# A change to a kernel

A Trainium2 kernel in raw Bass. Each change is traced through the code before it is run; then its result is given, and at the end why.

## The inputs

From the reference program:

~~~python
kernel_name = 'mk_gps_d2_gnn_r8_1a3e74'
~~~

The reference program's inputs, by name, type and shape:

~~~text
x: float32 [6250, 256]
src: int32 [200000]
dst: int32 [200000]
edge_weight: float32 [200000]
L0_gnn_Wq: float32 [256, 25]
L0_gnn_bq: float32 [25]
L0_gnn_Wk: float32 [256, 25]
L0_gnn_bk: float32 [25]
L0_mix_Wqkv: float32 [768, 256]
L0_mix_ln1_g: float32 [256]
L0_mix_ln1_b: float32 [256]
L0_mix_W1: float32 [256, 256]
L0_mix_b1: float32 [256]
L0_mix_W2: float32 [256, 256]
L0_mix_b2: float32 [256]
L0_mix_ln2_g: float32 [256]
L0_mix_ln2_b: float32 [256]
L0_ffn_attention_mask: float32 [8, 1, 1, 512]
L0_ffn_wr: float32 [256, 1]
L0_ffn_br: float32 [1]
L0_ffn_w1: float32 [256, 1024]
L0_ffn_b1: float32 [1024]
L0_ffn_w2: float32 [1024, 256]
L0_ffn_b2: float32 [256]
L1_gnn_W: float32 [256, 256]
L1_gnn_b: float32 [256]
L1_mix_Wq: float32 [256, 256]
L1_mix_Wk: float32 [256, 256]
L1_mix_Wv: float32 [256, 256]
L1_mix_Wm: float32 [256, 256]
L1_mix_W1: float32 [512, 512]
L1_mix_W2: float32 [512, 256]
L1_mix_g1: float32 [256]
L1_mix_b1: float32 [256]
L1_mix_g2: float32 [256]
L1_mix_b2: float32 [256]
L1_ffn_Wr: float32 [256, 8]
L1_ffn_br: float32 [8]
L1_ffn_W1: float32 [8, 256, 512]
L1_ffn_b1: float32 [8, 512]
L1_ffn_W2: float32 [8, 512, 256]
L1_ffn_b2: float32 [8, 256]
L1_ffn_gamma: float32 [256]
L1_ffn_beta: float32 [256]
~~~

## The kernel

This version passes the check below. Parts that the changes do not touch are left out, as marked.

~~~python
import concourse.bass as bass
from concourse import mybir
from contextlib import ExitStack
import numpy as np
F32 = mybir.dt.float32
I32 = mybir.dt.int32
BF16 = mybir.dt.bfloat16
U16 = mybir.dt.uint16
ALU = mybir.AluOpType
ACT = mybir.ActivationFunctionType
AX = mybir.AxisListType
P = 128
N, D, E = 6250, 256, 200000
KF = D // P
B = 125
NB = N // B
CH = 2
NC = NB // CH
TOK = CH * B
SUB = 4
G = P * SUB
NG = -(-E // G)
EP = NG * G
EC = EP // P
NS = NG + NB - 1
RING = 8
LAG = 4
AHEAD = 6
RW = 3
SMALL = 25
HEADS, HD = 8, 32
HH = P // HD
LN_EPS, ATT_EPS = 1e-5, 1e-6
TOPK = N // 2 - 1
SLOT = 17
# ... lines 36 to 42 stand in the diff
    def __init__(self, eng, sem):
        self.eng, self.sem, self.base, self.n = eng, sem, 0, 0
    def __call__(self, ins):
        ins.then_inc(self.sem, 1)
        self.n += 1
        self.eng.wait_ge(self.sem, self.base + self.n)
    def mark(self, ins):
        ins.then_inc(self.sem, 1)
        self.n += 1
    def all(self):
        self.eng.wait_ge(self.sem, self.base + self.n)
def settle(pool, cell, settled, before):
    pool.wait_ge(settled, before)
    pool.tensor_tensor(cell, cell, cell, ALU.add).then_inc(settled, 1)
class loop:
    def __init__(self, eng, times, steps=None, per=0):
        self.eng, self.times, self.steps, self.per = eng, times, steps, per
    def __enter__(self):
        self.f = self.eng.Fori(0, self.times)
        t = self.f.__enter__()
        if self.steps:
            s = self.steps
            self.before = s.base + s.n
            s.base, s.n = self.before + t * self.per, 0
        return t
    def __exit__(self, *a):
        if self.steps and a[0] is None:
            s = self.steps
            assert s.n == self.per, (s.n, self.per)
            s.base, s.n = self.before + self.times * self.per, 0
        return self.f.__exit__(*a)
def gps_kernel(nc, A, out):
    ctx = ExitStack()
    phase_sems = []
    def sem(name):
        held = nc.semaphore(name)
        phase_sems.append((held, held.__enter__()))
        return phase_sems[-1][1]
    def pool_dma_sem(name):
        return ctx.enter_context(nc.semaphore(name))
    def end_phase():
        with nc.Block() as block:
            @block.sync
            def _(sp):
                for _, s in phase_sems:
                    sp.sem_clear(s)
        while phase_sems:
            phase_sems.pop()[0].__exit__(None, None, None)
    def sb(c, name, shape, dt=F32):
        return c.enter_context(nc.sbuf_tensor(name, shape, dt))
    def pb(c, name, shape=(P, 512), dt=F32):
        return c.enter_context(nc.psum_tensor(name, list(shape), dt))
    def one(ap):
        return ap.rearrange("p a n -> p (a n)")
    def rows(dram):
        return dram.rearrange("(b p) d -> p b d", p=B)
    table0 = nc.dram_tensor("table0", [N, D + SMALL], F32).ap()
    table1 = nc.dram_tensor("table1", [N, D], F32).ap()
    spill_rec = [nc.dram_tensor(f"spill_rec{i}", [P, EC, RW], F32).ap() for i in range(2)]
    spill_pos = [nc.dram_tensor(f"spill_pos{i}", [P, EC], I32).ap() for i in range(2)]
    rec_d = [nc.dram_tensor(f"records{i}", [EP, RW], F32).ap() for i in range(2)]
    with ctx:
        ident = sb(ctx, "ident", [P, P])
        ones = sb(ctx, "ones", [P, P])
        lower = sb(ctx, "lower", [P, P])
        iota_n = sb(ctx, "iota_n", [P, B])
        iota_p = sb(ctx, "iota_p", [P, 1])
        eps = sb(ctx, "eps", [P, 1])
        ident16 = sb(ctx, "ident16", [P, P], BF16)
        cell = sb(ctx, "cell", [1, 1], I32)
        slot_pos = sb(ctx, "slot_pos", [P, 2, SLOT], I32)
        slot_rec = sb(ctx, "slot_rec", [P, 2, SLOT, RW])
        sent = [pool_dma_sem(f"sent{h}") for h in range(2)]
        sent_unsorted = [pool_dma_sem(f"sent_unsorted{h}") for h in range(2)]
        step_blk = [sb(ctx, f"step_blk{i}", [1, NS], I32) for i in range(2)]
        step_grp = [sb(ctx, f"step_grp{i}", [1, NS], I32) for i in range(2)]
        first_step = [sb(ctx, f"first_step{i}", [1, NG + 1], I32) for i in range(2)]
        step_node = [sb(ctx, f"step_node{i}", [P, NS]) for i in range(2)]
        X = sb(ctx, "X", [B, NB, D])
        room = sb(ctx, "room", [P, NB, D])
# ... lines 123 to 140 left out
        def own_room(p, n, after=False):
# ... lines 142 to 148 left out
        class Places:
            def __init__(self, dve, steps, blk, base, pos, posi, first, n, origin, scratch):
                self.dve, self.st, self.n = dve, steps, n
                self.cols, self.at = slice(first, first + n), slice(first - origin, first - origin + n)
# ... lines 153 to 192 left out
        def sort_edges():
            names = ("dst", "src")
            with ExitStack() as c:
# ... lines 196 to 202 left out
                mv_first = Turns("head", HEAD_TURNS)
# ... lines 204 to 232 left out
                with nc.Block() as block:
                    @block.sync
                    def _(sp):
# ... lines 236 to 248 left out
                        mv_first.sp(sp, 0, HEAD_TURNS)
# ... lines 250 to 281 left out
                    def _(dve):
# ... lines 283 to 359 left out
                        with dve.If(dve.value_load(fallen[0:1, 0:1], min_val=0, max_val=EP) > 0):
                            st(dve.memset(scan[:, :], 1.0))
                            for first in range(0, EC, WIDE):
                                every = Places(dve, st, blkd, base_d, scan, blki, first, min(WIDE, EC - first), 0, scratch)
# ... lines 364 to 380 left out
                turns = EC // (2 * SLOT)
# ... lines 382 to 395 left out
        class Mover:
# ... lines 397 to 402 left out
            def sp(self, sp):
                m = SLOT
# ... lines 405 to 411 left out
            def pool(self, pool):
                m = SLOT
# ... lines 414 to 426 left out
        class Turns:
            def __init__(self, name, turns):
# ... lines 429 to 431 left out
                moved[0] += 2 * SLOT * turns
            def sp(self, sp, first, n):
                def turn(i):
                    for h in range(2):
                        at = self.at + first * 2 * SLOT + h * SLOT
                        cols = bass.ds(i * (2 * SLOT) + at, SLOT)
                        if not (isinstance(i, int) and self.at + first == 0):
                            sp.wait_ge(sent[h], i * (16 * SLOT) + 8 * (self.at + first * 2 * SLOT))
                        sp.dma_start(slot_rec[:, h, :, :], spill_rec[1][:, cols, :]).then_inc(self.filled[h], 16)
                        sp.dma_start(slot_pos[:, h, :], spill_pos[1][:, cols]).then_inc(self.filled[h], 16)
                if self.at + first == 0:
                    turn(0)
                    first, n = 1, n - 1
# ... lines 445 to 447 left out
            def pool(self, pool):
                with loop(pool, self.turns) as i:
                    for h in range(2):
                        pool.wait_ge(self.filled[h], i * 32 + 32)
                        settle(pool, cell[0:1, 0:1], self.settled, i * 2 + h)
                        for j in range(SLOT):
# ... lines 454 to 456 left out
                for h in range(2):
                    pool.wait_ge(sent[h], 8 * (self.at + 2 * SLOT * self.turns))
        class Rsqrt:
# ... lines 460 to 466 left out
            def moments(self, dve, st, first, rows_of):
                for b in range(CH):
                    st.mark(dve.bn_stats(self.stats[:, first + b, :], rows_of[b]))
                st.all()
                for b in range(CH):
                    st.mark(dve.bn_aggr(self.mv[:, first + b, :], self.stats[:, first + b, :]))
# ... lines 473 to 534 left out
        def first_layer(edge, turns, batches):
            with ExitStack() as c:
# ... lines 537 to 567 left out
                with nc.Block() as block:
                    @block.sync
                    def _(sp):
                        done = 0
                        for i, (first, n, before) in enumerate(batches):
# ... lines 573 to 576 left out
                            sp.dma_start(spill_pos[1][:, first:first + n], posi[:, first:first + n]).then_inc(spilled, 16)
# ... lines 578 to 677 left out
                    def _(act):
# ... lines 679 to 700 left out
                        for k in range(NC):
# ... lines 702 to 716 left out
                            act.activation(edge["kT"][:, k * CH:(k + 1) * CH, :], psKT[0:SMALL, 0:TOK].rearrange("p (b n) -> p b n", b=CH),
# ... lines 718 to 750 left out
                    def _(dve):
# ... lines 752 to 776 left out
                        places = [Places(dve, steps, blkf, base, pos, posi, first, n, 0, scratch) for first, n, _ in batches]
# ... lines 778 to 794 left out
                        st.mark(dve.tensor_reduce(edge["m"][:, :], k_all[:, :, :], AX.X, ALU.add))
                        st.mark(dve.memset(edge["l"][:, :], 1.0))
# ... lines 797 to 843 left out
        def second_layer(edge_l, turns, batches):
            BITS = 16
            with ExitStack() as c:
# ... lines 847 to 932 left out
                with nc.Block() as block:
                    @block.sync
                    def _(sp):
                        done = 0
                        for i, (first, n, before) in enumerate(batches):
# ... lines 938 to 941 left out
                            sp.dma_start(spill_pos[1][:, first:first + n], posi[:, first - first_col:first - first_col + n]).then_inc(stored, 16)
# ... lines 943 to 1178 left out
                    def _(dve):
# ... lines 1180 to 1259 left out
                        for first, n, _ in batches:
                            p = Places(dve, steps, blkf, base, pos, posi, first, n, first_col, scratch)
# ... lines 1262 to 1405 left out
        def transposed(c, name, srcs):
# ... lines 1407 to 1423 left out
            def pe_chunks(pe, first, second):
                def chunk(k, end):
                    pe.wait_ge(xT_done, k * n_src + n_src)
                    first(k)
# ... lines 1428 to 1448 left out
        def mlp(name, srcs, experts, width, func, per, final, setup=None, extra=(), store=None):
            nk, nf = KF * len(srcs), width // P
            with ExitStack() as c:
# ... lines 1452 to 1466 left out
                with nc.Block() as block:
# ... lines 1468 to 1480 left out
                    def _(pe):
                        pe.wait_ge(loaded, n_loads)
                        def first(k):
# ... lines 1484 to 1501 left out
                        pe_chunks(pe, first, second)
# ... lines 1503 to 1593 left out
        def edge_softmax(edge):
            name, W = "gat", D + SMALL
            kT, m, l = edge["kT"], edge["m"], edge["l"]
# ... lines 1597 to 1851 left out
                lg, ex, rw, sc, top = (sb(c, f"{name}_{x}", [1, n_e]) for x in ("lg", "ex", "rw", "sc", "top"))
                mx, sm = sb(c, name + "_mx", [1, 1]), sb(c, name + "_sm", [1, 1])
                ps, ps2, ps3 = pb(c, name + "_ps"), pb(c, name + "_ps2"), pb(c, name + "_ps3")
                loaded, own, col_done, mean_mm, mT_done, lg_mm, to_exp, exp_done, w_done, w_mm = (
                    sem(f"{name}_{x}") for x in ("loaded", "own", "col", "mean_mm", "mT", "lg_mm", "to_exp", "exp", "w", "w_mm"))
                with nc.Block() as block:
                    @block.sync
                    def _(sp):
                        sp.dma_start(wr[:, :, :], A["L1_ffn_Wr"]).then_inc(loaded, 16)
                        sp.dma_start(br[:, :], A["L1_ffn_br"]).then_inc(loaded, 16)
                    @block.tensor
                    def _(pe):
                        pe.wait_ge(col_done, 1)
                        for f in range(KF):
                            last = pe.matmul(ps[:, f:f + 1], colsum[:, f * P:(f + 1) * P], ones[0:B, 0:1], start=True, stop=True)
                        last.then_inc(mean_mm, 1)
                        pe.wait_ge(mT_done, 1)
                        pe.wait_ge(loaded, 32)
                        for f in range(KF):
                            last = pe.matmul(ps2[0:1, 0:n_e], mT[:, f:f + 1], wr[:, f, :], start=(f == 0), stop=(f == KF - 1))
                        last.then_inc(lg_mm, 1)
                        pe.wait_ge(w_done, 1)
                        pe.matmul(ps3[0:B, 0:2], ones[0:1, 0:B], lg[:, 0:2], start=True, stop=True).then_inc(w_mm, 1)
                    @block.scalar
                    def _(act):
                        for i in range(3):
                            act.wait_ge(to_exp, i + 1)
                            k = n_e if i < 2 else 2
                            act.activation(ex[:, 0:k], lg[:, 0:k], ACT.Exp).then_inc(exp_done, 1)
                    @block.vector
                    def _(dve):
                        st = Steps(dve, own)
                        dve.tensor_reduce(colsum[:, :], XN[0:B, :, :].rearrange("p b d -> p d b"), AX.X, ALU.add).then_inc(col_done, 1)
                        dve.wait_ge(mean_mm, 1)
                        dve.tensor_scalar(mT[:, :], ps[:, 0:KF], 1.0 / N, None, ALU.mult).then_inc(mT_done, 1)
                        dve.wait_ge(lg_mm, 1)
                        dve.wait_ge(loaded, 32)
                        st(dve.tensor_tensor(lg[:, :], ps2[0:1, 0:n_e], br[:, :], ALU.add))
                        def softmax(i, k, dst):
                            st(dve.tensor_reduce(mx[:, :], lg[:, 0:k], AX.X, ALU.max))
                            dve.tensor_scalar(lg[:, 0:k], lg[:, 0:k], mx[:, 0:1], None, ALU.subtract).then_inc(to_exp, 1)
                            dve.wait_ge(exp_done, i + 1)
                            st(dve.tensor_reduce(sm[:, :], ex[:, 0:k], AX.X, ALU.add))
                            st(dve.reciprocal(sm[:, :], sm[:, :]))
                            st(dve.tensor_scalar(dst, ex[:, 0:k], sm[:, 0:1], None, ALU.mult))
                        softmax(0, n_e, rw[:, :])
                        st(dve.tensor_scalar(sc[:, :], rw[:, :], float(N), cap, ALU.mult, ALU.max))
                        st(dve.reciprocal(sc[:, :], sc[:, :]))
                        st(dve.tensor_scalar(sc[:, :], sc[:, :], cap, None, ALU.mult))
                        st(dve.tensor_tensor(lg[:, :], rw[:, :], sc[:, :], ALU.mult))
                        softmax(1, n_e, rw[:, :])
                        st(dve.max(top[:, :], rw[:, :]))
                        st(dve.max_index(topi[:, :], top[:, :], rw[:, :]))
                        st(dve.tensor_copy(lg[:, 0:2], top[:, 0:2]))
                        softmax(2, 2, rw[:, 0:2])
                        dve.tensor_copy(lg[:, 0:2], rw[:, 0:2]).then_inc(w_done, 1)
                        dve.wait_ge(w_mm, 1)
                        dve.tensor_copy(topw[:, :], ps3[0:B, 0:2])
        sort_edges()
        end_phase()
        XN = sb(ctx, "XN", [P, NB, D])
        def blk(k, b):
            return bass.ds(k * CH + b, 1)
        def scaled(dve, st, norm, dst, src_of, gain, offset, freed=None):
            for b in range(CH):
                last = dve.scalar_tensor_tensor(dst[:, b, :], src_of(b), norm.mean(b), gain[:, :], ALU.subtract, ALU.mult)
                if b < CH - 1 or freed is None:
                    st.mark(last)
            if freed is not None:
                last.then_inc(freed[0], 1)
                dve.wait_ge(freed[0], freed[1])
            st.all()
            for b in range(CH):
                st.mark(dve.scalar_tensor_tensor(dst[:, b, :], dst[:, b, :], norm.rstd(b), offset[:, :], ALU.mult, ALU.add))
            st.all()
        edge = {"m": sb(ctx, "edge_m", [B, NB]), "l": sb(ctx, "edge_l", [B, NB])}
        with ExitStack() as c0:
            edge["kT"] = sb(c0, "edge_kT", [SMALL, NB, B])
            first_layer(edge, FIRST_TURNS, [(HEAD_COLS, 408, HEAD_COLS // (2 * SLOT) - HEAD_TURNS), (HEAD_COLS + 408, 204, 16)])
            end_phase()
            edge_softmax(edge)
            end_phase()
        left = EC // (2 * SLOT) - HEAD_TURNS - FIRST_TURNS
        second_layer(edge["l"], left, [(782, 238, 10), (1020, 544, 17)])
        end_phase()
        assert moved[0] == EC, moved
        edge_sums()
        end_phase()
        layer_norm("ln_h", X, XN)
        end_phase()
        topi = sb(ctx, "topi", [1, 8], mybir.dt.uint32)
        topw = sb(ctx, "topw", [B, 2])
        route_experts(topi, topw)
        end_phase()
        bb = sb(ctx, "expert_bias", [B, D])
        held = {}
        def expert(name, shape):
            def load(sp, e):
                if e not in held:
                    held[e] = sp.value_load(topi[0:1, e:e + 1], min_val=0, max_val=7)
                return shape(A[name][bass.ds(held[e], 1)])
            return load
        def both_biases(dve, st, b2, held):
            st(dve.tensor_scalar(bb[:, :], b2[0][:, :], topw[:, 0:1], None, ALU.mult))
            st(dve.scalar_tensor_tensor(bb[:, :], b2[1][:, :], topw[:, 1:2], bb[:, :], ALU.mult, ALU.add))
        def mixed(dve, st, k, ys, b2, tmp, fin, norm, held):
            st(dve.scalar_tensor_tensor(tmp[:, :, :], ys[0], topw[:, 0:1], XN[0:B, bass.ds(k * CH, CH), :], ALU.mult, ALU.add))
            dve.scalar_tensor_tensor(tmp[:, :, :], ys[1], topw[:, 1:2], tmp[:, :, :], ALU.mult, ALU.add).then_inc(fin, 1)
            dve.wait_ge(fin, k + 1)
            st(dve.tensor_tensor(tmp[:, :, :], tmp[:, :, :], bb[:, :].unsqueeze(1).broadcast_to([B, CH, D]), ALU.add))
            norm.of(dve, st, lambda b: tmp[:, b, :])
            scaled(dve, st, norm, tmp, lambda b: tmp[:, b, :], held[0], held[1])
            x = X[:, bass.ds(k * CH, CH), :]
            return dve.tensor_tensor(x, x, tmp[:, :, :], ALU.add)
        s_out = pool_dma_sem("out_written")
        def written(sp, done):
            with loop(sp, NC) as k:
                sp.wait_ge(done, k + 1)
                sp.dma_start(rows(out)[:, bass.ds(k * CH, CH), :], X[:, bass.ds(k * CH, CH), :]).then_inc(s_out, 16)
            sp.wait_ge(s_out, 16 * NC)
        spec = (expert("L1_ffn_W1", lambda a: a.rearrange("e p k f -> (e p) k f")), expert("L1_ffn_b1", lambda a: a.rearrange("e p f -> (e p) f")),
                expert("L1_ffn_W2", lambda a: a.rearrange("e p f d -> (e p) f d")), expert("L1_ffn_b2", lambda a: a.rearrange("e d -> (e d)").partition_broadcast(B)))
        mlp("ffn1", [XN], [spec, spec], 2 * D, ACT.Gelu, RowNorm.PER + 2 + 2 * CH, mixed, setup=both_biases,
            extra=(A["L1_ffn_gamma"], A["L1_ffn_beta"]), store=written)
        end_phase()
def lay_out(inputs):
    a = {k: np.asarray(v) for k, v in inputs.items()}
    def halves(w):
        return np.ascontiguousarray(w.reshape(-1, P, w.shape[-1]).transpose(1, 0, 2))
    def edges(v, fill):
        out = np.full((P * EC,), fill, v.dtype)
        out[:E] = v
        return out.reshape(P, EC)
    o = {"x": a["x"], "src": None, "dst": None}
    pad_key = NB * B + B // 2
    o["src"], o["dst"] = edges(a["src"], pad_key), edges(a["dst"], pad_key)
    o["edge_weight"] = edges(a["edge_weight"], 0)
    wq, wk = a["L0_gnn_Wq"], a["L0_gnn_Wk"]
    o["L0_gnn_Wqk"] = halves(np.concatenate([wq, wk], 1))
    o["L0_gnn_bqk"] = np.concatenate([a["L0_gnn_bq"], a["L0_gnn_bk"]])[None]
    o["L0_gnn_bk"] = a["L0_gnn_bk"][:, None]
    w = a["L0_mix_Wqkv"].T
    o["L0_mix_Wq"], o["L0_mix_Wkv"] = halves(w[:, :D]), halves(w[:, D:])
    o["L0_mix_W1"], o["L0_mix_W2"] = halves(a["L0_mix_W1"].T), halves(a["L0_mix_W2"].T)
    o["L0_mix_b1"] = np.ascontiguousarray(a["L0_mix_b1"].reshape(-1, P).T)
    for n in ("L0_mix_b2", "L0_mix_ln1_g", "L0_mix_ln1_b", "L0_mix_ln2_g", "L0_mix_ln2_b", "L0_ffn_b2", "L0_ffn_br",
              "L1_gnn_b", "L1_mix_g1", "L1_mix_b1", "L1_mix_g2", "L1_mix_b2", "L1_ffn_gamma", "L1_ffn_beta", "L1_ffn_b2"):
        o[n] = a[n]
    for n in ("L0_mix_ln1_g", "L0_mix_ln1_b", "L1_mix_g1", "L1_mix_b1"):
        o[n + "T"] = np.ascontiguousarray(a[n].reshape(-1, P).T)
    o["L0_ffn_wr"] = a["L0_ffn_wr"].reshape(-1)
    o["L0_ffn_w1"], o["L0_ffn_w2"] = halves(a["L0_ffn_w1"]), halves(a["L0_ffn_w2"])
    o["L0_ffn_b1"] = np.ascontiguousarray(a["L0_ffn_b1"].reshape(-1, P).T)
    o["L1_gnn_W"] = halves(a["L1_gnn_W"])
    o["L1_mix_Wq"] = halves(a["L1_mix_Wq"])
    o["L1_mix_Wkv"] = halves(np.concatenate([a["L1_mix_Wk"], a["L1_mix_Wv"]], 1))
    for n in ("L1_mix_Wm", "L1_mix_W1", "L1_mix_W2", "L1_ffn_Wr"):
        o[n] = halves(a[n])
    o["L1_ffn_br"] = a["L1_ffn_br"][None]
    o["L1_ffn_W1"] = np.stack([halves(x) for x in a["L1_ffn_W1"]])
    o["L1_ffn_W2"] = np.stack([halves(x) for x in a["L1_ffn_W2"]])
    o["L1_ffn_b1"] = np.ascontiguousarray(a["L1_ffn_b1"].reshape(8, -1, P).transpose(0, 2, 1))
    return o
def kernel(**inputs):
    import concourse.bacc as bacc
    from concourse.bass_utils import run_bass_kernel_spmd
    arrays = lay_out(inputs)
# ... lines 2019 to 2024 left out
~~~

## The check

Each version is built for the chip and then run in the instruction-level simulator with its race detector on. The run must end, and the outputs must be finite and agree with the reference within bounds. A version can fail by a data race, a semaphore race, a deadlock, NaN or inf, wrong values, a read of memory that it has not written, or a refusal by the build. The simulator fills memory that was never written with NaN and refuses most reads of bytes that still belong to an earlier tile.

## Change 1, to the kernel above

~~~diff
--- before.py
+++ after.py
@@ -36,7 +36,7 @@
 BIG = 1e30
 HEAD_COLS = 170
 HEAD_TURNS = 1
-FIRST_TURNS = 12
+FIRST_TURNS = 16
 ACT_BLKS = 27
 R, R_DVE = 5, 3
 class Steps:
~~~

### Trace

1. The diff has one hunk: `FIRST_TURNS` goes from 12 to 16. It sets the turn count passed to `first_layer`, and through `left = EC // (2 * SLOT) - HEAD_TURNS - FIRST_TURNS` the count passed to `second_layer`. It touches the reads of `spill_pos[1]` and `spill_rec[1]`, the slot buffers `slot_pos` and `slot_rec`, and the semaphores `sent` and `filled`. No shape changes.

2. Constants. NG = ceil(200000/512) = 391, EP = 200192, EC = 1564. A turn moves 2·17 = 34 columns, so there are 1564/34 = 46 turns. Before: 1 + 12 + 33. After: 1 + 16 + 29. `assert moved[0] == EC, moved` sees 34·46 = 1564 in both, so this check does not refuse the build.

3. Columns per phase. The head moves 0..33. The first layer starts at 34: before it ended at 34 + 408 = 442, now it ends at 34 + 544 = 578. The second layer started at 442; it now starts at 578 and ends at 578 + 986 = 1564.

4. Does the first layer now read columns not yet spilled? Its batches are (170, 408, 170//34 - 1 = 4) and (578, 204, 16). The third field is the number of layer turns that may precede that spill: 34 + 4·34 = 170 and 34 + 16·34 = 578 match the batch starts exactly. Turns 0 to 3 read 34..169. A middle turn, 8, reads 306..339, inside the first batch. The last turn, 15, reads 544..577, also inside it. The old count of 12 was below 16, so the unseen lines 573 to 576 must cope with a `before` at or above the turn count. With 16 all turns fit before the second spill, and none needs it. This place closes on the numbers.

5. Semaphore values of `sent`. The wait is `i * (16 * SLOT) + 8 * (self.at + first * 2 * SLOT)`. For the second layer `self.at` is now 578: at i = 0 the wait is 8·578 = 4624. Each half has had 17 turns of 17 sends at 16 each, 17·17·16 = 4624. The value is exact. The closing Pool wait of the first layer, 8·(34 + 34·16) = 4624, agrees. No hang comes from these counts, which are derived from `self.at`.

6. Are the second layer's batch limits derived as well? The call is `second_layer(edge["l"], left, [(782, 238, 10), (1020, 544, 17)])`, with literal 10 and 17. Under the old start, 442 + 10·34 = 782 and 442 + 17·34 = 1020, exact. Under the new start, 578 + 10·34 = 918 and 578 + 17·34 = 1156. The correct limits would be 6 and 13, so the literals are four turns too large.

7. Running SP's second-layer order by hand, with the third field as in step 4: turns 0 to 5 read 578..781, which the first layer's second batch spilled (578 + 204 = 782). Turn 6 has `cols` from 578 + 204 = 782 for h = 0 and 799 for h = 1, executing `sp.dma_start(slot_pos[:, h, :], spill_pos[1][:, cols])`. The printed writer of columns 782..1019 is `sp.dma_start(spill_pos[1][:, first:first + n], posi[...]).then_inc(stored, 16)` with first = 782. It stands on the same SP stream after ten turns, so turns 6 to 9 read 782..917 before it is issued. Could a wait save turn 6? `sent[h]` counts only earlier scatters; nothing there waits for `stored`, and no wait can help against a write later in the same stream. Lines 938 to 941 are left out, but the passing code's exact 10 and 17 fit only this use.

8. What arrives? `spill_pos` is an internal DRAM tensor, and no printed line fills columns 782 up before this. The head, the first layer and the second layer each spill their own range. So `slot_pos` receives never-written bytes, and Pool then uses it in the 17 sends per half as destination rows of the records. A NaN fill pattern read as an integer index is not a row below EP = 200192 of the records, so the access is also out of bounds.

9. Remaining places. After the first spill, turns 10 to 16 read 918..1155, of which 1020..1155 are again unwritten. There is also a later race: turn 9's read of 884..917 is not waited for by SP before the spill write over 782..1019. The Trainium skill on DMA says that DMAs on one engine or queue are not ordered without a completion semaphore. That write comes after the unwritten read at turn 6, so the race is met later.

10. Weighing. The first layer, the assert and the `sent` counts hold. The literals 10 and 17 were not moved with the new start, and the order in the SP stream makes turn 6 read unwritten positions on every schedule. The race on `spill_pos[1]` ranks behind it, as do wrong sorted records. The forecast is a failure by reading memory never written, or by the out-of-range index taken from it.

Verdict before the run: it reads memory that it has not written, or goes out of bounds (chance of passing: 4 in 100).

### Result

The version read memory that it had not written, or went out of bounds.

~~~text
RuntimeError: Attempt to read data for DRAM tensor spill_pos1 accessed memory that's uninitialized
~~~

## Trying a fix

Steps 6 and 7 found this fault. The message's `spill_pos1` is `spill_pos[1]`, read by second-layer turns ahead of the spills at 782 and 1020. The limits must be (782 - 578)/34 = 6 and (1020 - 578)/34 = 13; the first layer's 4 and 16 already fit.

~~~diff
--- before.py
+++ after.py
@@ -1933,5 +1933,5 @@
             end_phase()
         left = EC // (2 * SLOT) - HEAD_TURNS - FIRST_TURNS
-        second_layer(edge["l"], left, [(782, 238, 10), (1020, 544, 17)])
+        second_layer(edge["l"], left, [(782, 238, 6), (1020, 544, 13)])
         end_phase()
         assert moved[0] == EC, moved
~~~

Six turns end at column 782, thirteen at 1020, and the remaining sixteen at 1564, so every spill precedes its reads. `left` stays 29 and the `sent` counts follow `self.at`. No storage is added. The main risk is in the left-out first-layer lines, where the limit 16 now equals the turn count instead of exceeding it; an empty tail or an unexpected order there could still fail. Chance of passing: 88 in 100.

The patched version passed the check.

The run shows that the limits 6 and 13 together are enough for the check; the patched version was not run on a chip. The patch cures the fault and keeps all 16 first-layer turns. The two limits changed together, so neither is proven alone. Both spills now stand four turns earlier in the second layer. How SP uses the third batch field stays in left-out lines. The limits are still literals, as is the first layer's 16.

## Why change 1 failed

The rule comes from the code and the message: a column must be written before it is read, so each batch's limit must count turns from the column where that layer starts. On a chip (not run) stale DRAM words would serve as destination positions, so records would go to wrong or out-of-range rows. That is real harm, not only an objection of the checker. With 12 turns the same literals were exact, which protected the kernel before the change.

The trace in hindsight. The forecast was right. Step 7 decided it, on the arithmetic of step 6. Steps 7 and 8 rested on the left-out lines that use the third batch field and on what fills `spill_pos[1]`; the message and the passing run bear out the reading, though the message gives no turn or column. The out-of-range index of step 8 was not reached. The race of step 9, between turn 9's read of 884..917 and the later spill, was not reported and also rests on left-out lines. Step 9 puts its rule too broadly: within one queue of one DMA engine a later packet's write does come after an earlier packet's read. The pair could race only where the two DMAs handle the same bytes on different engines, which the step does not show. By the same reading the patched version lacks it: its first spill comes after turns 0 to 5, which end at column 781.

To carry over. When a constant shifts work between phases, recompute every literal that counts from the phase's start, here the number of turns allowed before each spill. Totals and semaphore targets derived from the running position can stay correct while such literals go stale.
